# A change to a kernel

A Trainium2 kernel in raw Bass. Each change is traced through the code before it is run; then its result is given, and at the end why.

## The inputs

From the reference program:

~~~python
kernel_name = 'mk_flamingo_gated_d1_seqx_r4_f62d6f'
~~~

The reference program's inputs, by name, type and shape:

~~~text
x: float32 [16, 100, 512]
ctx_2048: float32 [16, 361, 512]
mask_BxS2_bf1: bool [16, 361]
g_xattn: float32 [1]
g_ffn: float32 [1]
L0_xattn_Wq: float32 [512, 512]
L0_xattn_Wk: float32 [512, 128]
L0_xattn_Wv: float32 [512, 128]
L0_xattn_Wo: float32 [512, 512]
L0_ffn_w_gate: float32 [2048, 512]
L0_ffn_w_up: float32 [2048, 512]
L0_ffn_w_down: float32 [512, 2048]
L0_ffn_ln_weight: float32 [2048]
~~~

## The kernel

This version passes the check below. Parts that the changes do not touch are left out, as marked.

~~~python
from contextlib import ExitStack
import concourse.bass as bass
from concourse import mybir
F32 = mybir.dt.float32
F32R = mybir.dt.float32r
BF16 = mybir.dt.bfloat16
U8 = mybir.dt.uint8
U16 = mybir.dt.uint16
ALU = mybir.AluOpType
ACT = mybir.ActivationFunctionType
AX_X = mybir.AxisListType.X
P = 128
B, SQ, D = 16, 100, 512
SK = 361
SKP = SK + 1
CT_BUFS = 3
G, HPG, DH = 4, 4, 32
H = G * HPG
HQ = HPG * SQ
C = D // P
CTW = C * SK + 1
F = 2048
FC = F // P
NJ = F // 512
T = B * SQ
NT, TAIL = T // P, T % P
KT = 121
KT_AT = [0, 120, 240]
KT_USED = [120, 120, 121]
UNITS = len(KT_AT) * G
PAIRS = H // 2
ROWS_S = 3 * DH + 5
ROWS = ROWS_S + 2
XG = 4
WCH = 3 * C
QCH = 1024
QN = WCH * F // QCH
MASKED = float(2 ** 100)
ROUND = float(1.5 * 2 ** 23)
MIDDLE = 2 ** 14
LN_EPS, Q_EPS, RMS_EPS = 1e-5, 1e-5, 1e-6
ABS_EARLY = 5
ABS_AT = {2: 5, 4: 6, 6: 7, 8: 8, 10: 9, 12: 10, 14: 11}
SCORES_AT = {8 + i: (i // 4, 2 * (i % 4)) for i in range(8)}
QK_STEPS = {5: 0, 9: 1, 13: 2}
SLOTS = 5
EARLY_SLOTS = 3
STORED_K = 2 * SKP * 4
QUANT_BYTES = QCH * 2
NORMALISE_BEHIND = {3: (0, 1), 5: (2,)}
O_TILES = (2, 3, 4, B)
BEHIND = {0: [("t", 2, 4)],
# ... lines 53 to 59 left out
def flamingo_block(nc, x, ctx_t, mask, gates, wq, wk, wv, wo, w_ffn, ln_w, alibi_q, alibi_k, eye, out):
    base = (nc.sbuf_base + 31) // 32 * 32
    place = [base]
    def at(offset, name, shape, dt):
        return nc.alloc_sbuf_tensor_at(name, shape, dt, offset=offset)
    def size(shape, dt):
        n = 2 if dt == BF16 else 4
        for s in shape[1:]:
            n *= s
        return (n + 31) // 32 * 32
    def new(name, shape, dt):
        t = at(place[0], name, shape, dt)
        place[0] += size(shape, dt)
        return t
    def over(start, *specs):
        got = []
        for name, shape, dt in specs:
            got.append(at(start, name, shape, dt))
            start += size(shape, dt)
        return got, start
    ident = new("ident", [P, P], F32)
# ... lines 81 to 116 left out
    assert e <= r_v
    abs_b = [over(r_o + i * size([P, XG, 2, HQ], F32R), (f"abs_b{i}", [P, F], F32))[0][0] for i in range(2)]
    abs_bufs = [abs_a0, abs_a1, *abs_b]
    (xl0, xl1, xt0), e = over(r_v, ("xl0", [P, C, HQ], F32R), ("xl1", [P, C, HQ], F32R), ("xt0", [SQ, XG, D], F32))
    assert e <= r_c
    (xh0, xt1), r_x = over(r_p, ("xh0", [P, C, HQ], F32R), ("xt1", [SQ, XG, D], F32))
    assert r_x <= end_a
    xh, xl = [xh0, xh1], [xl0, xl1]
    xt = [xt0, xt1]
    nm_q = new("nm_q", [SQ, 2 * H], F32R)
    nm_t = new("nm_t", [2 * H, SQ], F32R)
    row_max = [new(f"row_max{i}", [SQ, H], F32) for i in range(2)]
    inv_sum = new("inv_sum", [P, HQ], F32)
    sum_kept = new("sum_kept", [P, HQ], F32)
    ks.append(new("ks4", [ROWS, G, SKP], F32R))
    assert place[0] <= nc.sbuf_usable_end
    end_all = place[0]
    (aq_f,), e = over(r_x, ("aq_f", [ROWS, G, HQ], F32))
    (mask_u, mask_r), e = over(e, ("mask_u", [B, SK], U8), ("mask_r", [B, SK], F32R))
    assert e <= end_all
# ... lines 137 to 156 left out
    def cols(n):
        used[0] += n
        assert used[0] <= small.shape[1]
        return small[:, used[0] - n:used[0]]
# ... lines 161 to 178 left out
    q_scratch = nc.dram_tensor("q_scratch", [B, 2, P, HQ], F32, kind="Internal").ap()
    m_scratch = nc.dram_tensor("m_scratch", [B, SK], F32, kind="Internal").ap()
# ... lines 181 to 183 left out
    with ctx:
        def psum(name, shape):
            return ctx.enter_context(nc.psum_tensor(name, shape, F32))
        def sem(name):
            return ctx.enter_context(nc.semaphore(name))
        bank = [psum(f"bank{i}", [P, 512]) for i in range(4)]
        wide = [psum(f"wide{i}", [P, 2, 512]) for i in range(2)]
# ... lines 191 to 216 left out
        w_scale_set = sem("w_scale_set")
        quant_loaded = [sem(f"quant_loaded{i}") for i in range(2)]
        quant_step, quant_done = sem("quant_step"), sem("quant_done")
        ct_in = [sem(f"ct_in{i}") for i in range(CT_BUFS)]
        cth_ready, ctl_ready = sem("cth_ready"), sem("ctl_ready")
        k_done, v_done, v_ready = sem("k_done"), sem("v_done"), sem("v_ready")
        kh_ready, kl_ready = sem("kh_ready"), sem("kl_ready")
        qk_in = [sem(f"qk_in{i}") for i in range(SLOTS)]
        s_done, s_maxed = sem("s_done"), sem("s_maxed")
        nm_split, nm_turned, nm_ready, nm_in = sem("nm_split"), sem("nm_turned"), sem("nm_ready"), sem("nm_in")
        st_done, exp_done = sem("st_done"), sem("exp_done")
        pv_done, o_ready = sem("pv_done"), sem("o_ready")
        log_ready, inv_ready, newton_step = sem("log_ready"), sem("inv_ready"), sem("newton_step")
        o_copied = sem("o_copied")
        lnw_in = sem("lnw_in")
        halves_in = sem("halves_in")
        half_sums, halves_swapped = sem("half_sums"), sem("halves_swapped")
        first_rounded, second_rounded = sem("first_rounded"), sem("second_rounded")
        halves_whole, halves_turned = sem("halves_whole"), sem("halves_turned")
# ... lines 236 to 252 left out
        def pairs_loop(eng, first, count, step):
            with eng.Fori(0, count // 2) as i:
                for j in range(2):
                    step(i * 2 + (first + j), (first + j) % 2, i + (first + j) // 2)
        def abs_buffer(n):
            return n % 2 if n < ABS_EARLY else 2 + (n - ABS_EARLY) % 2
        def abs_count(n):
            return (n if n < ABS_EARLY else n - ABS_EARLY) // 2 + 1
        def turned_at(b):
            return wide[1][0:2 * H, 0, 400:400 + SQ] if b == 0 else bank[2][0:2 * H, 400:400 + SQ]
        def qk_count(b):
            return 96 * (b // SLOTS + 1)
        def ffn_steps(eng, step):
            for t in range(3):
                step(t, t % 2, t // 2)
            pairs_loop(eng, 3, 6, step)
            for t, rows in ((9, (P, P, P)), (10, (P, P, TAIL)), (11, (P, P, 0))):
                step(t, t % 2, t // 2, *rows)
        block = ctx.enter_context(nc.Block())
        @block.sync
        def _(sp):
            def load_x(s):
                if s >= 2:
                    sp.wait_ge(xt_done, (s - 1) * C)
                sp.dma_start(xt[s % 2][:, :, :], x[s * XG:(s + 1) * XG].rearrange("b q d -> q b d")).then_inc(x_in[s % 2], 16)
# ... lines 278 to 291 left out
            def store_q(s):
                sp.wait_ge(qh_ready, (s + 1) * HPG)
                sp.wait_ge(ql_ready, (s + 1) * HPG)
                for k in range(XG):
                    sp.dma_start(q_scratch[s * XG + k].rearrange("t p n -> p t n"),
                                 qhl[s % 2][:, k, :, :].bitcast(F32)).then_inc(q_stored[s % 2], 16)
            def load_ct(b):
                if b >= CT_BUFS:
                    sp.wait_ge(v_done, b - CT_BUFS + 1)
                    sp.wait_ge(ctl_ready, b - CT_BUFS + 1)
                sp.dma_start(ct[b % CT_BUFS][:, 0:C * SK], ctx_t[b].rearrange("(p c) s -> p (c s)", p=P)).then_inc(ct_in[b % CT_BUFS], 16)
            for s in range(B // XG):
                store_q(s)
                if s == 0:
                    sp.wait_ge(pads_set, 1)
                if s < CT_BUFS:
                    load_ct(s)
            def store_max(b):
                sp.wait_ge(nm_ready, b + 1)
                for part in range(2):
                    sp.dma_start(qs[b % SLOTS][ROWS_S + part:ROWS_S + part + 1, :, :].bitcast(F32).rearrange("p g (h q) -> p (g h) q", h=HPG),
                                 nm_t[H * part:H * part + H, :].bitcast(F32)).then_inc(nm_in, 16)
            def late_rows():
                for slot in range(EARLY_SLOTS, SLOTS):
                    for rows, src in ((qs[slot][96:101, :, :], qs[0][96:101, :, :]), (ks[slot][96:103, :, :], ks[0][96:103, :, :])):
                        sp.dma_start(rows.bitcast(F32), src.bitcast(F32)).then_inc(rows_in, 16)
            def load_qk(b):
                slot = b % SLOTS
                q, n = q_scratch[b:b + 1], "o t (d g) n -> (o t d) g n"
                for rows, src in ((qs[slot][0:2 * DH], q), (qs[slot][2 * DH:3 * DH], q[:, 0:1])):
                    sp.dma_start(rows.bitcast(F32), src.rearrange(n, g=G)).then_inc(qk_in[slot], 16)
                for third, part in enumerate((0, 0, 1)):
                    sp.dma_start(ks[slot][DH * third:DH * (third + 1)].bitcast(F32),
                                 k_all[:, b, part, :].bitcast(F32)).then_inc(qk_in[slot], 16)
                if b == EARLY_SLOTS:
                    store_max(1)
# ... lines 328 to 354 left out
            def load_xb(t, par, rows=P):
                if not (isinstance(t, int) and t < 2):
                    sp.wait_ge(x1_ready, t - 1)
                for r in range(0, P, rows):
                    sp.dma_start(xb[par][r:r + rows, :], x_rows[bass.ds(t * P, rows)]).then_inc(xb_in[par], 16)
# ... lines 360 to 367 left out
            def store_out(t, par, rows=P):
                sp.wait_ge(out_ready, t + 1)
                sp.dma_start(out_rows[bass.ds(t * P, rows)], ob[par][0:rows, :]).then_inc(out_stored[par], 16)
            def turn_y(t, rows=P):
                if not (isinstance(t, int) and t == 0):
                    sp.wait_ge(down_done, t)
                for n in range(2):
                    sp.wait_ge(y_whole[n], t + 1)
                    sp.dma_start_transpose(yq[:, 8 * n:8 * n + 8, 0:rows],
                                           y_int[0:rows, F // 2 * n:F // 2 * (n + 1)]).then_inc(y_turned[n], 16)
            def turn_xq(t, rows=P):
                sp.wait_ge(x_whole, t)
                if t >= 2:
                    sp.wait_ge(gu_done, (t - 1) * NJ)
                sp.dma_start_transpose(xq[t % 2][:, :, 0:rows], x_int[0:rows, :]).then_inc(xq_turned, 16)
            def turn_y_halves():
                sp.wait_ge(halves_whole, 2)
                sp.dma_start_transpose(yq_halves[:, :, :], y_int[:, 0:F // 2]).then_inc(halves_turned, 16)
# ... lines 386 to 407 left out
            def passed():
                pool.sem_inc(pool_passed, 1)
            def x_rstd(s, par, turn):
                pool.wait_ge(mv_done, (s + 1) * XG)
                passed()
                nc.gpsimd.tensor_scalar(var_eps[par][0:SQ, :], mv[par][0:SQ, 1:2 * XG:2], LN_EPS, None, ALU.add).then_inc(var_set, 1)
                pool.wait_ge(var_set, s + 1)
                nc.gpsimd.tensor_tensor(rstd[par][0:SQ, :], var_eps[par][0:SQ, :],
                                        minus_half[0:SQ, :].broadcast_to([SQ, XG]), ALU.pow).then_inc(rstd_set, 1)
# ... lines 417 to 422 left out
            def load_quant(n):
                nc.gpsimd.dma_start(quant_in[n % 2][:, :], w_ffn[n // 2, :, n % 2 * QCH:(n % 2 + 1) * QCH]).then_inc(quant_loaded[n % 2], 16)
# ... lines 425 to 442 left out
            def ln_rstd(t, rows=P):
                pool.wait_ge(ln_step, t * 2 + 2)
                passed()
                nc.gpsimd.tensor_scalar(f_ve[0:rows], f_mv[0:rows, 1:2], LN_EPS, None, ALU.add).then_inc(f_rstd_set, 1)
                pool.wait_ge(f_rstd_set, t * 2 + 1)
                nc.gpsimd.tensor_tensor(f_rstd[0:rows], f_ve[0:rows], minus_half[0:rows], ALU.pow).then_inc(f_rstd_set, 1)
            def o_low(t, rows=P):
                pool.wait_ge(oh_ready, t + 1)
                for r in range(0, P, rows):
                    op = nc.gpsimd.tensor_tensor(ol[:, :, r:r + rows], o_t[:, :, bass.ds(t * P, rows)], oh[:, :, r:r + rows].bitcast(F32),
                                                 ALU.subtract)
                op.then_inc(ol_ready, 1)
            def weigh(t, par, blocks, rows=P):
                for j in blocks:
                    if j == 0 and not (isinstance(t, int) and t < 2):
                        pool.wait_ge(y_whole[0], t - 1)
                        pool.wait_ge(y_whole[1], t - 1)
                    pool.wait_ge(h_done, t * NJ + (j + 1))
                    c = slice(512 * j, 512 * j + 512)
                    nc.gpsimd.tensor_tensor(z[par][0:rows, c], h[0:rows, c], lnw[0:rows, c], ALU.mult).then_inc(z_done, 1)
            def y_first(t, par, rows=P):
                pool.wait_ge(y_rounded, t * 2 + 1)
                if not (isinstance(t, int) and t == 0):
                    pool.wait_ge(y_turned[0], t * 16)
                passed()
                nc.gpsimd.tensor_scalar(y_int[0:rows, 0:F // 2], z[par][0:rows, 0:F // 2], -ROUND, 1.0, ALU.add, ALU.mult).then_inc(y_whole[0], 1)
            def rms(t, rows=P):
                pool.wait_ge(rms_sum_set, t + 1)
                passed()
                nc.gpsimd.tensor_scalar(f_var[0:rows], f_cc[0:rows], RMS_EPS, None, ALU.add).then_inc(rms_var_set, 1)
                pool.wait_ge(rms_var_set, t + 1)
                nc.gpsimd.tensor_tensor(f_r[0:rows], f_var[0:rows], minus_half[0:rows], ALU.pow).then_inc(rms_set, 1)
            def keep_x1(t, par, turn, rows=P):
                pool.wait_ge(x1_ready, t + 1)
                if not (isinstance(t, int) and t < 2):
                    pool.wait_ge(out_stored[par], turn * 16)
                passed()
                nc.gpsimd.tensor_copy(ob[par][0:rows, :], x1[par][0:rows, :]).then_inc(x1_kept, 1)
# ... lines 481 to 508 left out
        def _(act):
            def copy_high(dst, src, scale=1.0):
                return nc.scalar.activation(dst, src, ACT.Identity, scale=scale)
            def x_high(s):
                for c in range(C):
                    act.wait_ge(xt_done, s * C + (c + 1))
                    if c == 0 and s > 1:
                        act.wait_ge(q_done, (s - 1) * HPG)
                    copy_high(xh[s % 2][:, c, :], bank[c][:, 0:HQ]).then_inc(xh_ready, 1)
            def load_abs(n):
                if n >= 2 and n not in (ABS_EARLY, ABS_EARLY + 1):
                    act.wait_ge(abs_done, n - 1)
                if n in (ABS_EARLY, ABS_EARLY + 1):
                    act.wait_ge(q_stored[n - ABS_EARLY], 16 * (B // 2))
                buf = abs_buffer(n)
                act.dma_start(abs_bufs[buf][:, :], w_ffn[n]).then_inc(abs_loaded[buf], 16)
            def sum_abs(n):
                buf = abs_buffer(n)
                act.wait_ge(abs_loaded[buf], 16 * abs_count(n))
                nc.scalar.activation(abs_bufs[buf][:, :], abs_bufs[buf][:, :], ACT.Abs,
                                     accum_out=w_abs[:, n:n + 1]).then_inc(abs_done, 1)
            def q_high(s, heads):
                for h in heads:
                    act.wait_ge(q_done, s * HPG + (h + 1))
                    if h == 0 and s > 1:
                        act.wait_ge(q_stored[s % 2], 16 * XG * (s // 2))
                    copy_high(qhl[s % 2][:, :, 0, h * SQ:(h + 1) * SQ], bank4[h][:, 0:HQ].rearrange("p (b q) -> p b q", b=XG),
                              scale=float(DH) ** -0.5).then_inc(qh_ready, 1)
            def split_ctx(b):
                act.wait_ge(ct_in[b % CT_BUFS], 16 * (b // CT_BUFS + 1))
                if b >= 2:
                    act.wait_ge(k_done, b - 1)
                copy_high(cth[b % 2][:, :], ct[b % CT_BUFS][:, :]).then_inc(cth_ready, 1)
            act.wait_ge(wq_in, 16)
            copy_high(wq_h[:, :, :], wq_f[:, :, :]).then_inc(wq_high, 1)
            x_high(0)
            act.wait_ge(wkv_in, 32 * C)
            copy_high(wk_h[:, :, :], wk_f[:, :, :]).then_inc(wk_high, 1)
            act.wait_ge(const_in, 80)
            nc.scalar.activation(gate_t, gate_in, ACT.Tanh).then_inc(gate_done, 1)
# ... lines 549 to 565 left out
            def ctx_step(b):
                if b in ABS_AT and ABS_AT[b] + 1 < WCH:
                    load_abs(ABS_AT[b] + 1)
                if b + 1 < B:
                    split_ctx(b + 1)
                act.wait_ge(v_done, b + 1)
                copy_high(v_all[:, b, :], bank[2 + b % 2][0:KT, 0:3 * P]).then_inc(v_ready, 1)
                act.wait_ge(k_done, b + 1)
                copy_high(k_all[:, b, 0, :], bank[b % 2][:, 0:SKP]).then_inc(kh_ready, 1)
                if b == 12:
                    turned_max(0)
                if b in ABS_AT:
                    sum_abs(ABS_AT[b])
                if b == 0:
                    load_abs(ABS_EARLY)
            def exps(b, *units):
                for j in units:
                    act.wait_ge(st_done, b * UNITS + (j + 1))
                    if j % G == 0 and b > 0:
                        act.wait_ge(pv_done, b * 3 - (2 - j // G))
                    nc.scalar.activation(p_t[:, j, :], bank[j % 2][0:KT, 0:HQ], ACT.Exp).then_inc(exp_done, 1)
            def turned_max(b):
                act.wait_ge(nm_turned, b + 1)
                if b > 0:
                    act.wait_ge(nm_in, b * 32)
                copy_high(nm_t[:, :], turned_at(b)).then_inc(nm_ready, 1)
            def keep_pv(b):
                act.wait_ge(pv_done, b * 3 + 3)
                nc.scalar.activation(o_t[:, :, b * SQ:(b + 1) * SQ], bank[2][:, 0:HQ].rearrange("p (h q) -> p h q", h=HPG),
                                     ACT.Identity).then_inc(o_copied, 1)
            def keep_sums(b):
                if b > 0:
                    act.wait_ge(newton_step, b * 2 - 1)
                nc.scalar.activation(sum_kept[:, :], bank[3][:, 0:HQ], ACT.Identity).then_inc(o_copied, 1)
            def log_sums(b):
                act.wait_ge(o_copied, b * 2 + 2)
                if not (isinstance(b, int) and b == 0):
                    act.wait_ge(o_ready, b)
                nc.scalar.activation(log_sum[:, :], sum_kept[:, :], ACT.Ln).then_inc(log_ready, 1)
            def inverse_sums(b):
                act.wait_ge(log_ready, b + 1)
                nc.scalar.activation(inv_sum[:, :], log_sum[:, :], ACT.Exp, scale=-1.0).then_inc(inv_ready, 1)
            def o_high(t, rows=P):
                if isinstance(t, int) and t < 4:
                    act.wait_ge(o_ready, O_TILES[t])
                if not (isinstance(t, int) and t == 0):
                    act.wait_ge(wo_done, t)
                for r in range(0, P, rows):
                    op = copy_high(oh[:, :, r:r + rows], o_t[:, :, bass.ds(t * P, rows)])
                op.then_inc(oh_ready, 1)
            def xq_round(t, rows=P):
                act.wait_ge(scales_ready, t + 1)
                if isinstance(t, int) and t == 1:
                    act.wait_ge(first_turned, 1)
                elif not (isinstance(t, int) and t == 0):
                    act.wait_ge(x_whole, t - 1)
                nc.scalar.activation(xq_f[0:rows, :], xd[0:rows, :], ACT.Identity,
                                     bias=(round_mid if isinstance(t, int) and t == 0 else round_up)[0:rows],
                                     scale=f_s[0:rows]).then_inc(xq_rounded, 1)
            def xq_whole(t, rows=P):
                act.wait_ge(xq_rounded, t + 1)
                if not (isinstance(t, int) and t == 1):
                    act.wait_ge(xq_turned, (t - 1) * 16)
                nc.scalar.activation(x_int[0:rows, :], xq_f[0:rows, :], ACT.Identity, bias=minus_round[0:rows]).then_inc(x_whole, 1)
            def first_out():
                act.wait_ge(first_turned, 1)
                nc.scalar.activation(xq[0][:, :, :], wide[1][:, 0, :].bitcast(U16)[:, 0:C * P].rearrange("p (c n) -> p c n", c=C),
                                     ACT.Identity, bias=minus_mid).then_inc(first_ready, 1)
# ... lines 634 to 654 left out
            def last_attention_step():
                exps(B - 1, 4, 5)
                log_sums(B - 2)
                inverse_sums(B - 2)
                xq_round(0)
                exps(B - 1, 6, 7)
                first_out()
                exps(B - 1, 8, 9, 10, 11)
# ... lines 663 to 673 left out
            def silu(t, par, j, rows=P):
                if j == 0:
                    act.wait_ge(c_ready, t * 3 + 1)
                act.wait_ge(gu_done, t * NJ + (j + 1))
                if not (isinstance(t, int) and t == 0 and j < 2):
                    act.wait_ge(h_done, t * NJ + (j - 1))
                nc.scalar.activation(silu_g[j % 2][0:rows, :], wide[j % 2][0:rows, 0, :], ACT.Silu,
                                     scale=f_cg[par][0:rows]).then_inc(silu_done, 1)
            def square(t, n, rows):
                act.wait_ge(h_done, t * NJ + 2 * (n + 1))
                if not (isinstance(t, int) and t == 0 and n == 0):
                    act.wait_ge(sq_done, t * 2 + n)
                if n == 0 and not (isinstance(t, int) and t == 0):
                    act.wait_ge(rms_sum_set, t)
                nc.scalar.activation(sq_junk[0:rows, :], h[0:rows, F // 2 * n:F // 2 * (n + 1)], ACT.Square,
                                     accum_out=f_ssq[0:rows, n:n + 1]).then_inc(sq_done, 1)
            def y_round(t, par, n, rows=P):
                if n == 0:
                    act.wait_ge(qs_ready, t + 1)
                half = z[par][0:rows, F // 2 * n:F // 2 * (n + 1)]
                nc.scalar.activation(half, half, ACT.Identity, bias=round_up[0:rows],
                                     scale=f_qs[par][0:rows]).then_inc(y_rounded, 1)
            def y_second(t, par, rows=P):
                act.wait_ge(y_rounded, t * 2 + 2)
                if not (isinstance(t, int) and t == 0):
                    act.wait_ge(y_turned[1], t * 16)
                nc.scalar.activation(y_int[0:rows, F // 2:F], z[par][0:rows, F // 2:F], ACT.Identity,
                                     bias=minus_round[0:rows]).then_inc(y_whole[1], 1)
# ... lines 702 to 729 left out
            def square_halves(j):
                act.wait_ge(h_done, NT * NJ + (j + 1))
                if j == 0:
                    act.wait_ge(sq_done, NT * 2)
                    act.wait_ge(rms_sum_set, NT)
                c = slice(512 * j, 512 * j + 512)
                nc.scalar.activation(sq_junk[:, c], h[:, c], ACT.Square, accum_out=f_ssq[:, j:j + 1]).then_inc(half_sums, 1)
# ... lines 737 to 747 left out
        def _(dve):
# ... lines 749 to 768 left out
            def norm_x(s, par):
                dve.wait_ge(rstd_set, s + 1)
                for k in range(XG):
                    nc.vector.tensor_scalar(xt[par][:, k, :], xt[par][:, k, :], mv[par][0:SQ, 2 * k:2 * k + 1],
                                            rstd[par][0:SQ, k:k + 1], ALU.subtract, ALU.mult).then_inc(xn_ready, 1)
            def x_low(s):
                for c in range(C):
                    dve.wait_ge(xh_ready, s * C + c + 1)
                    nc.vector.tensor_tensor(xl[s % 2][:, c, :], bank[c][:, 0:HQ], xh[s % 2][:, c, :].bitcast(F32), ALU.subtract).then_inc(xl_ready, 1)
            def q_low(s, heads):
                for h in heads:
                    dve.wait_ge(qh_ready, s * HPG + h + 1)
                    nc.vector.scalar_tensor_tensor(
                        out=qhl[s % 2][:, :, 1, h * SQ:(h + 1) * SQ], in0=bank4[h][:, 0:HQ].rearrange("p (b q) -> p b q", b=XG),
                        scalar=float(DH) ** -0.5, in1=qhl[s % 2][:, :, 0, h * SQ:(h + 1) * SQ].bitcast(F32),
                        op0=ALU.mult, op1=ALU.subtract).then_inc(ql_ready, 1)
            def constant_rows(i):
                dve.wait_ge(const_in, 80)
                nc.vector.tensor_copy(qs[i][96:101, :, :], aq_f[96:101, :, :]).then_inc(alibi_set, 1)
                nc.vector.tensor_copy(ks[i][96:103, :, :], ak_f[96:103, :, :]).then_inc(alibi_set, 1)
            def ctx_low(b):
                dve.wait_ge(cth_ready, b + 1)
                nc.vector.tensor_tensor(ctl[b % 2][:, :], ct[b % CT_BUFS][:, :], cth[b % 2][:, :].bitcast(F32), ALU.subtract).then_inc(ctl_ready, 1)
            stats_x(0, 0)
            norm_x(0, 0)
            dve.wait_ge(wq_high, 1)
            nc.vector.tensor_tensor(wq_l[:, :, :], wq_f[:, :, :], wq_h[:, :, :].bitcast(F32), ALU.subtract).then_inc(wq_low, 1)
            x_low(0)
            stats_x(1, 1)
# ... lines 798 to 800 left out
            dve.wait_ge(wk_high, 1)
            nc.vector.tensor_tensor(wk_l[:, :, :], wk_f[:, :, :], wk_h[:, :, :].bitcast(F32), ALU.subtract).then_inc(wk_low, 1)
            for s in range(B // XG):
                q_low(s, (0, 1))
# ... lines 805 to 815 left out
            def ctx_step(b):
                if b + 1 < B:
                    ctx_low(b + 1)
                dve.wait_ge(kh_ready, b + 1)
                nc.vector.tensor_tensor(k_all[:, b, 1, :], bank[b % 2][:, 0:SKP], k_all[:, b, 0, :].bitcast(F32), ALU.subtract).then_inc(kl_ready, 1)
            def weight_sums():
                dve.wait_ge(abs_done, WCH)
                nc.vector.tensor_reduce(w_sum, w_abs.rearrange("p (m c) -> p m c", m=3), AX_X, ALU.add).then_inc(wstat, 1)
            def weight_scales():
                dve.wait_ge(w_total, 1)
                nc.vector.tensor_scalar(w_mean, bank[3][:, 400:403], 1.0 / (D * F), Q_EPS, ALU.mult, ALU.max).then_inc(wstat, 1)
                dve.wait_ge(wstat, 2)
                nc.vector.reciprocal(w_scale, w_mean).then_inc(w_scale_set, 1)
                nc.vector.tensor_scalar(w_g, w_mean[:, 0:1], 1.0 / 127.0, None, ALU.mult).then_inc(wstat, 1)
                nc.vector.tensor_scalar(w_u, w_mean[:, 1:2], 1.0 / 127.0, None, ALU.mult).then_inc(wstat, 1)
                dve.wait_ge(gate_done, 1)
                nc.vector.tensor_scalar(w_dg, w_mean[:, 2:3], gate_t[:, 1:2], 1.0 / 127.0, ALU.mult, ALU.mult).then_inc(wstat, 1)
            def largest_scores(b, u):
                dve.wait_ge(s_done, b * PAIRS + (u + 1))
                nc.vector.tensor_reduce(row_max[b % 2][:, 2 * u:2 * u + 2], wide[u % 2][0:SQ, :, 0:SK], AX_X, ALU.max).then_inc(s_maxed, 1)
            def split_max(b):
                dve.wait_ge(s_maxed, b * PAIRS + PAIRS)
                if b > 0:
                    dve.wait_ge(nm_turned, b)
                nc.vector.tensor_scalar(nm_q[:, 0:H], row_max[b % 2][:, :], -1.0, None, ALU.mult).then_inc(nm_split, 1)
                dve.wait_ge(nm_split, b * 2 + 1)
                nc.vector.scalar_tensor_tensor(out=nm_q[:, H:2 * H], in0=row_max[b % 2][:, :], scalar=-1.0,
                                               in1=nm_q[:, 0:H].bitcast(F32), op0=ALU.mult, op1=ALU.subtract).then_inc(nm_split, 1)
            def normalise(b, step):
                if step == 0:
                    dve.wait_ge(inv_ready, b + 1)
                    nc.vector.tensor_tensor(log_sum[:, :], sum_kept[:, :], inv_sum[:, :], ALU.mult).then_inc(newton_step, 1)
                elif step == 1:
                    dve.wait_ge(newton_step, b * 2 + 1)
                    nc.vector.scalar_tensor_tensor(out=log_sum[:, :], in0=log_sum[:, :], scalar=2.0, in1=inv_sum[:, :],
                                                   op0=ALU.subtract, op1=ALU.mult).then_inc(newton_step, 1)
                else:
                    dve.wait_ge(newton_step, b * 2 + 2)
                    o = o_t[:, :, bass.ds(b * SQ, SQ)]
                    nc.vector.scalar_tensor_tensor(out=o, in0=o, scalar=-1.0, in1=log_sum[:, :].rearrange("p (h q) -> p h q", h=HPG),
                                                   op0=ALU.mult, op1=ALU.mult).then_inc(o_ready, 1)
            for b in range(B):
                if b == B - 1:
                    weight_sums()
                ctx_step(b)
                if b == 1:
                    constant_rows(2)
                if b in SCORES_AT:
                    old, first = SCORES_AT[b]
                    for u in range(first, first + 2):
                        largest_scores(old, u)
                if b == 11:
                    split_max(0)
            def normalise_last():
                dve.wait_ge(o_copied, B * 2)
                nc.vector.reciprocal(inv_sum[:, :], sum_kept[:, :]).then_inc(newton_step, 1)
                dve.wait_ge(newton_step, B * 2 - 1)
                o = o_t[:, :, (B - 1) * SQ:B * SQ]
                nc.vector.tensor_tensor(o, o, inv_sum[:, :].rearrange("p (h q) -> p h q", h=HPG), ALU.mult).then_inc(o_ready, 1)
            split_max(1)
            weight_scales()
            for b in range(2, B):
                for u in range(PAIRS):
                    largest_scores(b, u)
                    if b >= 3:
                        for step in NORMALISE_BEHIND.get(u, ()):
                            normalise(b - 3, step)
                split_max(b)
                if b == 10:
                    dve.wait_ge(wo_high, 1)
                    nc.vector.tensor_tensor(wo_l[:, :, :], wo_f[:, :, :], wo_h[:, :, :].bitcast(F32), ALU.subtract).then_inc(wo_low, 1)
            def residual(t, par, turn, rows=P):
                r = slice(0, rows)
                dve.wait_ge(wo_done, t + 1)
                dve.wait_ge(xb_in[par], turn * 16 + (32 if isinstance(t, int) and t == NT else 16))
                if not (isinstance(t, int) and t < 2):
                    dve.wait_ge(x1_kept, t - 1)
                product = wide[t][:, t, :] if isinstance(t, int) and t < 2 else bank[0][:, :]
                nc.vector.scalar_tensor_tensor(out=x1[par][r, :], in0=product[r, :], scalar=gate_t[r, 0:1], in1=xb[par][r, :],
                                               op0=ALU.mult, op1=ALU.add).then_inc(x1_ready, 1)
            def x1_stats(t, par, rows=P):
                dve.wait_ge(x1_ready, t + 1)
                nc.vector.bn_stats(f_bn[0:rows], x1[par][0:rows, :]).then_inc(ln_step, 1)
            def x1_mean_var(t, rows=P):
                dve.wait_ge(ln_step, t * 2 + 1)
                dve.sem_inc(dve_passed, 1)
                nc.vector.bn_aggr(f_mv[0:rows], f_bn[0:rows]).then_inc(ln_step, 1)
            def center(t, par, rows=P):
                r = slice(0, rows)
                dve.wait_ge(ln_step, t * 2 + 2)
                if not (isinstance(t, int) and t == 0):
                    dve.wait_ge(xq_rounded, t)
                nc.vector.tensor_scalar(xd[r, :], x1[par][r, :], f_mv[r, 0:1], None, ALU.subtract).then_inc(xd_ready, 1)
            def xd_largest(t, rows=P):
                r = slice(0, rows)
                dve.wait_ge(xd_ready, t + 1)
                nc.vector.tensor_reduce(f_am[r], xd[r, :], AX_X, ALU.max, apply_absolute_value=True).then_inc(scale_step, 1)
            def xq_scales(t, par, rows=P):
# ... lines 914 to 918 left out
                nc.vector.reciprocal(f_inv[r], f_amc[r]).then_inc(scale_step, 1)
                nc.vector.tensor_scalar(f_cg[par][r], f_amc[r], w_g[r], None, ALU.mult).then_inc(c_ready, 1)
                dve.wait_ge(scale_step, t * 3 + 3)
                nc.vector.tensor_scalar(f_s[r], f_inv[r], f_rstd[r], 127.0, ALU.mult, ALU.mult).then_inc(scales_ready, 1)
            def h_factors(t, par, rows=P):
                r = slice(0, rows)
                nc.vector.tensor_scalar(f_c[par][r], f_amc[r], w_u[r], None, ALU.mult).then_inc(c_ready, 1)
                dve.wait_ge(c_ready, t * 3 + 2)
                nc.vector.tensor_scalar(f_c2[par][r], f_c[par][r], f_c[par][r], 1.0 / F, ALU.mult, ALU.mult).then_inc(c_ready, 1)
            def by_up(t, j, rows=P):
                r = slice(0, rows)
                dve.wait_ge(silu_done, t * NJ + (j + 1))
                if j == 0 and isinstance(t, int) and t == 0:
                    dve.wait_ge(st_done, B * UNITS)
                elif j == 0:
                    dve.wait_ge(z_done, t * NJ)
                    dve.wait_ge(sq_done, t * 2)
                nc.vector.tensor_tensor(h[r, 512 * j:512 * j + 512], silu_g[j % 2][r, :], wide[j % 2][r, 1, :], ALU.mult).then_inc(h_done, 1)
            def largest(t, par, n, rows=P):
                r = slice(0, rows)
                dve.wait_ge(z_done, t * NJ + 2 * (n + 1))
                nc.vector.tensor_reduce(f_zmax[r, n:n + 1], z[par][r, F // 2 * n:F // 2 * (n + 1)], AX_X, ALU.max,
                                        apply_absolute_value=True).then_inc(zmax_done, 1)
            def mean_square(t, par, rows=P):
                r = slice(0, rows)
                dve.wait_ge(sq_done, t * 2 + 2)
                dve.wait_ge(c_ready, t * 3 + 3)
                nc.vector.tensor_scalar(f_cc[r], f_ssq[r, 0:1], f_ssq[r, 1:2], f_c2[par][r], ALU.add, ALU.mult).then_inc(rms_sum_set, 1)
            def whole_largest(t, rows=P):
                r = slice(0, rows)
                dve.wait_ge(zmax_done, t * 2 + 2)
                nc.vector.tensor_reduce(f_zm[r], f_zmax[r], AX_X, ALU.max).then_inc(rms_step, 1)
            def h_scales(t, par, rows=P):
                r = slice(0, rows)
                n = t * 4
                dve.wait_ge(rms_set, t + 1)
                nc.vector.tensor_scalar(f_f[r], f_r[r], f_c[par][r], None, ALU.mult).then_inc(rms_step, 1)
                dve.wait_ge(rms_step, n + 2)
                nc.vector.tensor_scalar(f_ym[r], f_zm[r], f_f[r], Q_EPS, ALU.mult, ALU.max).then_inc(rms_step, 1)
                dve.wait_ge(rms_step, n + 3)
                nc.vector.reciprocal(f_yi[r], f_ym[r]).then_inc(rms_step, 1)
                nc.vector.tensor_scalar(f_dq[par][r], f_ym[r], w_dg[r], None, ALU.mult).then_inc(dq_ready, 1)
                dve.wait_ge(rms_step, n + 4)
                nc.vector.tensor_scalar(f_qs[par][r], f_yi[r], f_f[r], 127.0, ALU.mult, ALU.mult).then_inc(qs_ready, 1)
            def second_sublayer(t, par, rows=P):
                r = slice(0, rows)
                dve.wait_ge(down_done, t + 1)
                dve.wait_ge(x1_kept, t + 1)
                nc.vector.scalar_tensor_tensor(out=ob[par][r, :], in0=bank[1][r, :], scalar=f_dq[par][r], in1=ob[par][r, :],
                                               op0=ALU.mult, op1=ALU.add).then_inc(out_ready, 1)
# ... lines 969 to 990 left out
                by_up(t, 2, rows)
                largest(t, par, 0, rows)
                by_up(t, 3, rows)
                mean_square(t, par, rows)
                largest(t, par, 1, rows)
                whole_largest(t, rows)
                h_scales(t, par, rows)
                if not (isinstance(t, int) and t == 0):
                    second_sublayer(t - 1, 1 - par)
            residual(0, 0, 0)
            x1_stats(0, 0)
            nc.vector.tensor_copy(ident_b[:, :], ident[:, :]).then_inc(ident_set, 1)
            x1_mean_var(0)
            center(0, 0)
            xd_largest(0)
            xq_scales(0, 0)
            h_factors(0, 0)
            for step in range(3):
                normalise(B - 3, step)
# ... lines 1010 to 1018 left out
            def weigh_halves(j):
                dve.wait_ge(h_done, NT * NJ + (j + 1))
                if j == 0:
                    dve.wait_ge(halves_in, 32)
                    dve.wait_ge(y_whole[0], NT - 1)
                    dve.wait_ge(y_whole[1], NT - 1)
                c = slice(512 * j, 512 * j + 512)
                nc.vector.tensor_tensor(z[0][:, c], h[:, c], lnw_halves[:, c], ALU.mult).then_inc(z_done, 1)
            def halves_joined():
# ... lines 1028 to 1031 left out
                dve.wait_ge(halves_swapped, 1)
                nc.vector.tensor_tensor(f_ssq[:, 0:1], f_half[:, 0:1], bank[3][:, 0:1], ALU.add).then_inc(half_sums, 1)
                nc.vector.tensor_tensor(f_zm, f_half[:, 1:2], bank[3][:, 1:2], ALU.max).then_inc(rms_step, 1)
                dve.wait_ge(half_sums, 5)
                nc.vector.tensor_scalar(f_cc, f_ssq[:, 0:1], f_c2[0], None, ALU.mult).then_inc(rms_sum_set, 1)
            def round_halves():
                c = slice(512, 1024)
                dve.wait_ge(qs_ready, NT + 1)
                nc.vector.tensor_scalar(z[0][:, c], z[0][:, c], f_qs[0], ROUND, ALU.mult, ALU.add).then_inc(second_rounded, 1)
                dve.wait_ge(second_rounded, 1)
                dve.wait_ge(y_turned[0], NT * 16)
                nc.vector.tensor_scalar(y_int[:, c], z[0][:, c], -ROUND, 1.0, ALU.add, ALU.mult).then_inc(halves_whole, 1)
# ... lines 1044 to 1054 left out
        def _(pe):
            def three_pass(dst, pairs):
                last = len(pairs) * 3 - 1
                n = 0
                for (ah, al), (bh, bl) in pairs:
                    for a, b in ((ah, bh), (al, bh), (ah, bl)):
                        mm = nc.tensor.matmul(dst, a, b, start=(n == 0), stop=(n == last))
                        n += 1
                return mm
            def turn_x(s):
                for c in range(C):
                    for k in range(XG):
                        if c == 0:
                            pe.wait_ge(xn_ready, XG * s + k + 1)
                        if k == 0 and s > 0:
                            pe.wait_ge(xl_ready, C * (s - 1) + c + 1)
                        mm = nc.tensor.transpose(bank[c][:, k * SQ:(k + 1) * SQ], xt[s % 2][:, k, c * P:(c + 1) * P], ident[0:SQ, 0:SQ])
                    mm.then_inc(xt_done, 1)
# ... lines 1073 to 1089 left out
            def ctx_step(b):
                tile = ct[b % CT_BUFS]
                pe.wait_ge(ct_in[b % CT_BUFS], 16 * (b // CT_BUFS + 1))
                if b >= 2:
                    pe.wait_ge(v_ready, b - 1)
                for kt, k0 in enumerate(KT_AT):
                    for c in range(C):
                        mm = nc.tensor.matmul(bank[2 + b % 2][0:KT, kt * P:(kt + 1) * P], tile[:, c * SK + k0:c * SK + k0 + KT],
                                              wv_f[:, c, :], start=(c == 0), stop=(c == C - 1))
                mm.then_inc(v_done, 1)
                pe.wait_ge(ctl_ready, b + 1)
                if b >= 2:
                    pe.wait_ge(kl_ready, b - 1)
                three_pass(bank[b % 2][:, 0:SKP], [((wk_h[:, c, :], wk_l[:, c, :]),
                                                    (cth[b % 2][:, c * SK:c * SK + SKP], ctl[b % 2][:, c * SK:c * SK + SKP]))
                                                   for c in range(C)]).then_inc(k_done, 1)
            def weight_totals():
                pe.wait_ge(wstat, 1)
                pe.wait_ge(v_ready, B)
                nc.tensor.matmul(bank[3][:, 400:403], ones_all[:, :], w_sum, start=True, stop=True).then_inc(w_total, 1)
            def scores(b, u):
                if u == 0:
                    pe.wait_ge(qk_in[b % SLOTS], qk_count(b))
                if b > 0 or u > 1:
                    pe.wait_ge(s_maxed, b * PAIRS + (u - 1))
                if b == 1 and u == 1:
                    pe.wait_ge(nm_ready, 1)
                for k in range(2):
                    g, h = divmod(2 * u + k, HPG)
                    mm = nc.tensor.matmul(wide[u % 2][0:SQ, k, 0:SKP], qs[b % SLOTS][0:ROWS_S, g, h * SQ:(h + 1) * SQ],
                                          ks[b % SLOTS][0:ROWS_S, g, :], start=True, stop=True)
                mm.then_inc(s_done, 1)
            def scores_t(b, j):
                kt, g = divmod(j, G)
                if j == 0:
                    pe.wait_ge(nm_in, b * 32 + 32)
                    if b == 0:
                        pe.wait_ge(v_ready, B)
                        pe.wait_ge(kl_ready, B)
                if b > 0 or j > 1:
                    pe.wait_ge(exp_done, b * UNITS + (j - 1))
                nc.tensor.matmul(bank[j % 2][0:KT, 0:HQ], ks[b % SLOTS][:, g, KT_AT[kt]:KT_AT[kt] + KT], qs[b % SLOTS][:, g, :],
                                 start=True, stop=True).then_inc(st_done, 1)
            def values_and_sums(b, kt):
                n = KT_USED[kt]
                pe.wait_ge(exp_done, b * UNITS + G * (kt + 1))
                if kt == 0:
                    pe.wait_ge(nm_ready, min(b + 2, B))
                    if b > 0:
                        pe.wait_ge(o_copied, b * 2)
                for g in range(G):
                    nc.tensor.matmul(bank[2][32 * g:32 * g + 32, 0:HQ], v_all[0:n, b, kt * P + DH * g:kt * P + DH * (g + 1)],
                                     p_t[0:n, kt * G + g, :], start=(kt == 0), stop=(kt == 2), tile_position=(0, 32 * g))
                for g in range(G):
                    mm = nc.tensor.matmul(bank[3][32 * g:32 * g + 32, 0:HQ], ones_keys[0:n, :], p_t[0:n, kt * G + g, :],
                                          start=(kt == 0), stop=(kt == 2), tile_position=(0, 32 * g))
                mm.then_inc(pv_done, 1)
            def turn_maxima(b):
                pe.wait_ge(nm_split, b * 2 + 2)
                if b >= 2:
                    pe.wait_ge(o_copied, (b - 2) * 2 + 1)
                nc.tensor.transpose(turned_at(b), nm_q[:, :].bitcast(F32), ident[0:SQ, 0:SQ]).then_inc(nm_turned, 1)
            def behind(b, u):
                for kind, old, n in BEHIND[u]:
                    if not 0 <= b - old < B:
                        continue
                    if kind == "t":
                        scores_t(b - old, n)
                    elif kind == "pv":
                        values_and_sums(b - old, n)
                    elif b > old:
                        turn_maxima(b - old)
# ... lines 1162 to 1179 left out
            def attention_out(t, rows=P):
                pe.wait_ge(ol_ready, t + 1)
                if isinstance(t, int) and t == 0:
                    pe.wait_ge(wo_low, 1)
                    pe.wait_ge(s_maxed, B * PAIRS)
                elif isinstance(t, int) and t == 1:
                    pe.wait_ge(s_maxed, B * PAIRS)
                else:
                    pe.wait_ge(x1_ready, t)
                dst = wide[t][:, t, :] if isinstance(t, int) and t < 2 else bank[0][:, :]
                three_pass(dst[0:rows, :], [((oh[:, h, 0:rows], ol[:, h, 0:rows]), (wo_h[:, h, :], wo_l[:, h, :]))
                                                for h in range(HPG)]).then_inc(wo_done, 1)
            def first_turn_xq():
                pe.wait_ge(xq_rounded, 1)
                pe.wait_ge(nm_ready, B)
                pe.wait_ge(ident_set, 1)
                dst = wide[1][:, 0, :].bitcast(BF16)
                low = xq_f[:, :].bitcast(BF16)
                for c in range(C):
                    mm = nc.tensor.transpose(dst[:, c * P:(c + 1) * P], low[:, 2 * c * P:2 * (c + 1) * P:2], ident_b[:, :])
                mm.then_inc(first_turned, 1)
            def gate_up(t, par, blocks, rows=P):
                for j in blocks:
                    if j == 0 and isinstance(t, int) and t == 0:
# ... lines 1204 to 1269 left out
            def swap_halves():
                pe.wait_ge(half_sums, 4)
                for i in range(2):
                    mm = nc.tensor.matmul(bank[3][64 * i:64 * i + 64, 0:2], ident[:, 64 - 64 * i:128 - 64 * i], f_half[:, 0:2],
                                          start=True, stop=True, tile_position=(0, 64 * i))
                mm.then_inc(halves_swapped, 1)
# ... lines 1276 to 1294 left out
    def high(a):
        return (a.view(np.uint32) & np.uint32(0xFFFFF000)).view(np.float32)
# ... lines 1297 to 1305 left out
def kernel(x, ctx_2048, mask_BxS2_bf1, g_xattn, g_ffn, L0_xattn_Wq, L0_xattn_Wk, L0_xattn_Wv, L0_xattn_Wo,
# ... lines 1307 to 1311 left out
    def by_chunk(w):
        return np.asarray(w).reshape(-1, P, w.shape[-1]).transpose(1, 0, 2)
# ... lines 1314 to 1329 left out
    args = {name: nc.dram_tensor(name, a.shape, mybir.dt.from_np(a.dtype), kind="ExternalInput").ap()
            for name, a in given.items()}
    out = nc.dram_tensor("out", (B, SQ, D), F32, kind="ExternalOutput").ap()
# ... lines 1333 to 1336 left out
~~~

## The check

Each version is built for the chip and then run in the instruction-level simulator with its race detector on. The run must end, and the outputs must be finite and agree with the reference within bounds. A version can fail by a data race, a semaphore race, a deadlock, NaN or inf, wrong values, a read of memory that it has not written, or a refusal by the build. The simulator fills memory that was never written with NaN and refuses most reads of bytes that still belong to an earlier tile. The race detector takes semaphore waits and drains, with what follows from them, as order. Queue order serves between TensorE's matmuls and transposes, except in the row-tile case below; on another engine it does not order a compute instruction's write after an earlier compute instruction's read, whatever the distance. It also counts as data races, when nothing orders them, two engines on one PSUM bank and 32-partition quadrant, reads included; two matmuls from different row tiles of one tiling mode into one bank and quadrant; and two Pool instructions in which different Q7 cores both read or both write the same 16 partitions, the cores being counted from each operand's start partition. A wait on an engine's compute instruction covers its earlier compute instructions. Most reads of SBUF or PSUM bytes last written under another tensor's name are refused, padding included.

## Change 1, to the kernel above

~~~diff
--- before.py
+++ after.py
@@ -123,8 +123,8 @@
     assert r_x <= end_a
     xh, xl = [xh0, xh1], [xl0, xl1]
     xt = [xt0, xt1]
-    nm_q = new("nm_q", [SQ, 2 * H], F32R)
-    nm_t = new("nm_t", [2 * H, SQ], F32R)
+    nm_h = new("nm_h", [H, SQ], F32R)
+    nm_l = new("nm_l", [H, SQ], F32R)
     row_max = [new(f"row_max{i}", [SQ, H], F32) for i in range(2)]
     inv_sum = new("inv_sum", [P, HQ], F32)
     sum_kept = new("sum_kept", [P, HQ], F32)
@@ -223,7 +223,7 @@
         kh_ready, kl_ready = sem("kh_ready"), sem("kl_ready")
         qk_in = [sem(f"qk_in{i}") for i in range(SLOTS)]
         s_done, s_maxed = sem("s_done"), sem("s_maxed")
-        nm_split, nm_turned, nm_ready, nm_in = sem("nm_split"), sem("nm_turned"), sem("nm_ready"), sem("nm_in")
+        nm_turned, nm_high, nm_low, nm_in = sem("nm_turned"), sem("nm_high"), sem("nm_low"), sem("nm_in")
         st_done, exp_done = sem("st_done"), sem("exp_done")
         pv_done, o_ready = sem("pv_done"), sem("o_ready")
         log_ready, inv_ready, newton_step = sem("log_ready"), sem("inv_ready"), sem("newton_step")
@@ -259,7 +259,7 @@
         def abs_count(n):
             return (n if n < ABS_EARLY else n - ABS_EARLY) // 2 + 1
         def turned_at(b):
-            return wide[1][0:2 * H, 0, 400:400 + SQ] if b == 0 else bank[2][0:2 * H, 400:400 + SQ]
+            return wide[1][0:H, 0, 400:400 + SQ] if b == 0 else bank[2][0:H, 400:400 + SQ]
         def qk_count(b):
             return 96 * (b // SLOTS + 1)
         def ffn_steps(eng, step):
@@ -307,10 +307,10 @@
                 if s < CT_BUFS:
                     load_ct(s)
             def store_max(b):
-                sp.wait_ge(nm_ready, b + 1)
-                for part in range(2):
+                for part, (split, nm) in enumerate(((nm_high, nm_h), (nm_low, nm_l))):
+                    sp.wait_ge(split, b + 1)
                     sp.dma_start(qs[b % SLOTS][ROWS_S + part:ROWS_S + part + 1, :, :].bitcast(F32).rearrange("p g (h q) -> p (g h) q", h=HPG),
-                                 nm_t[H * part:H * part + H, :].bitcast(F32)).then_inc(nm_in, 16)
+                                 nm[:, :].bitcast(F32)).then_inc(nm_in, 16)
             def late_rows():
                 for slot in range(EARLY_SLOTS, SLOTS):
                     for rows, src in ((qs[slot][96:101, :, :], qs[0][96:101, :, :]), (ks[slot][96:103, :, :], ks[0][96:103, :, :])):
@@ -588,7 +588,7 @@
                 act.wait_ge(nm_turned, b + 1)
                 if b > 0:
                     act.wait_ge(nm_in, b * 32)
-                copy_high(nm_t[:, :], turned_at(b)).then_inc(nm_ready, 1)
+                copy_high(nm_h[:, :], turned_at(b), scale=-1.0).then_inc(nm_high, 1)
             def keep_pv(b):
                 act.wait_ge(pv_done, b * 3 + 3)
                 nc.scalar.activation(o_t[:, :, b * SQ:(b + 1) * SQ], bank[2][:, 0:HQ].rearrange("p (h q) -> p h q", h=HPG),
@@ -832,15 +832,15 @@
                 nc.vector.tensor_scalar(w_dg, w_mean[:, 2:3], gate_t[:, 1:2], 1.0 / 127.0, ALU.mult, ALU.mult).then_inc(wstat, 1)
             def largest_scores(b, u):
                 dve.wait_ge(s_done, b * PAIRS + (u + 1))
+                if b >= 2 and u == 0:
+                    dve.wait_ge(nm_turned, b - 1)
                 nc.vector.tensor_reduce(row_max[b % 2][:, 2 * u:2 * u + 2], wide[u % 2][0:SQ, :, 0:SK], AX_X, ALU.max).then_inc(s_maxed, 1)
-            def split_max(b):
-                dve.wait_ge(s_maxed, b * PAIRS + PAIRS)
+            def low_max(b):
+                dve.wait_ge(nm_high, b + 1)
                 if b > 0:
-                    dve.wait_ge(nm_turned, b)
-                nc.vector.tensor_scalar(nm_q[:, 0:H], row_max[b % 2][:, :], -1.0, None, ALU.mult).then_inc(nm_split, 1)
-                dve.wait_ge(nm_split, b * 2 + 1)
-                nc.vector.scalar_tensor_tensor(out=nm_q[:, H:2 * H], in0=row_max[b % 2][:, :], scalar=-1.0,
-                                               in1=nm_q[:, 0:H].bitcast(F32), op0=ALU.mult, op1=ALU.subtract).then_inc(nm_split, 1)
+                    dve.wait_ge(nm_in, b * 32)
+                nc.vector.scalar_tensor_tensor(out=nm_l[:, :], in0=turned_at(b), scalar=-1.0, in1=nm_h[:, :].bitcast(F32),
+                                               op0=ALU.mult, op1=ALU.subtract).then_inc(nm_low, 1)
             def normalise(b, step):
                 if step == 0:
                     dve.wait_ge(inv_ready, b + 1)
@@ -864,23 +864,23 @@
                     old, first = SCORES_AT[b]
                     for u in range(first, first + 2):
                         largest_scores(old, u)
-                if b == 11:
-                    split_max(0)
+                if b == 12:
+                    low_max(0)
             def normalise_last():
                 dve.wait_ge(o_copied, B * 2)
                 nc.vector.reciprocal(inv_sum[:, :], sum_kept[:, :]).then_inc(newton_step, 1)
                 dve.wait_ge(newton_step, B * 2 - 1)
                 o = o_t[:, :, (B - 1) * SQ:B * SQ]
                 nc.vector.tensor_tensor(o, o, inv_sum[:, :].rearrange("p (h q) -> p h q", h=HPG), ALU.mult).then_inc(o_ready, 1)
-            split_max(1)
             weight_scales()
             for b in range(2, B):
                 for u in range(PAIRS):
                     largest_scores(b, u)
+                    if u == 2:
+                        low_max(b - 1)
                     if b >= 3:
                         for step in NORMALISE_BEHIND.get(u, ()):
                             normalise(b - 3, step)
-                split_max(b)
                 if b == 10:
                     dve.wait_ge(wo_high, 1)
                     nc.vector.tensor_tensor(wo_l[:, :, :], wo_f[:, :, :], wo_h[:, :, :].bitcast(F32), ALU.subtract).then_inc(wo_low, 1)
@@ -997,6 +997,7 @@
                 h_scales(t, par, rows)
                 if not (isinstance(t, int) and t == 0):
                     second_sublayer(t - 1, 1 - par)
+            low_max(B - 1)
             residual(0, 0, 0)
             x1_stats(0, 0)
             nc.vector.tensor_copy(ident_b[:, :], ident[:, :]).then_inc(ident_set, 1)
@@ -1113,7 +1114,7 @@
                 if b > 0 or u > 1:
                     pe.wait_ge(s_maxed, b * PAIRS + (u - 1))
                 if b == 1 and u == 1:
-                    pe.wait_ge(nm_ready, 1)
+                    pe.wait_ge(nm_low, 1)
                 for k in range(2):
                     g, h = divmod(2 * u + k, HPG)
                     mm = nc.tensor.matmul(wide[u % 2][0:SQ, k, 0:SKP], qs[b % SLOTS][0:ROWS_S, g, h * SQ:(h + 1) * SQ],
@@ -1134,7 +1135,7 @@
                 n = KT_USED[kt]
                 pe.wait_ge(exp_done, b * UNITS + G * (kt + 1))
                 if kt == 0:
-                    pe.wait_ge(nm_ready, min(b + 2, B))
+                    pe.wait_ge(nm_low, min(b + 2, B))
                     if b > 0:
                         pe.wait_ge(o_copied, b * 2)
                 for g in range(G):
@@ -1145,10 +1146,12 @@
                                           start=(kt == 0), stop=(kt == 2), tile_position=(0, 32 * g))
                 mm.then_inc(pv_done, 1)
             def turn_maxima(b):
-                pe.wait_ge(nm_split, b * 2 + 2)
+                pe.wait_ge(s_maxed, b * PAIRS + PAIRS)
+                if b >= 1:
+                    pe.wait_ge(nm_low, b)
                 if b >= 2:
                     pe.wait_ge(o_copied, (b - 2) * 2 + 1)
-                nc.tensor.transpose(turned_at(b), nm_q[:, :].bitcast(F32), ident[0:SQ, 0:SQ]).then_inc(nm_turned, 1)
+                nc.tensor.transpose(turned_at(b), row_max[b % 2][:, :], ident[0:SQ, 0:SQ]).then_inc(nm_turned, 1)
             def behind(b, u):
                 for kind, old, n in BEHIND[u]:
                     if not 0 <= b - old < B:
@@ -1191,7 +1194,7 @@
                                                 for h in range(HPG)]).then_inc(wo_done, 1)
             def first_turn_xq():
                 pe.wait_ge(xq_rounded, 1)
-                pe.wait_ge(nm_ready, B)
+                pe.wait_ge(nm_low, B)
                 pe.wait_ge(ident_set, 1)
                 dst = wide[1][:, 0, :].bitcast(BF16)
                 low = xq_f[:, :].bitcast(BF16)
~~~

### Trace

1. The hunks in order.
 - Allocation: `nm_q` [100, 32] and `nm_t` [32, 100] become `nm_h` and `nm_l`, each [16, 100] F32R.
 - Semaphores: `nm_split` and `nm_ready` go; `nm_high` and `nm_low` come.
 - `turned_at`: 16 rows instead of 32, in `wide[1]` (b = 0) or `bank[2]`, columns 400:500.
 - `store_max`: each part waits for its own semaphore and reads its own tile.
 - `turned_max` (ACT): writes `nm_h` with scale -1.0 and increments `nm_high`.
 - DVE: `largest_scores` gains a wait on `nm_turned`; `split_max` becomes `low_max`, which reads PSUM and `nm_h` and writes `nm_l`.
 - DVE placement: `split_max(0)` at b == 11 becomes `low_max(0)` at b == 12; `split_max(1)` and `split_max(b)` go; `low_max(b - 1)` comes after u == 2; `low_max(B - 1)` comes before `residual(0, 0, 0)`.
 - PE: waits on `nm_ready` become waits on `nm_low`; `turn_maxima` waits on `s_maxed` and `nm_low` and transposes `row_max[b % 2]`.

2. Space. `nm_q` took 32*4 = 128 bytes and `nm_t` 400 rounded to 416, 544 together. The new pair takes 2*416 = 832, so growth is 288 bytes per partition. The total before it stands partly in omitted lines and cannot be formed. The overlay assertion `e <= end_all` only gains room.

3. Operand legality. `low_max` has `in0=turned_at(b)` in PSUM, `in1=nm_h` in SBUF and its output in SBUF, all on partitions 0 to 15. One PSUM tensor input is what the Trainium skill's PSUM page allows to a VectorE instruction. The transpose takes `row_max` [100, 16] F32 and gives [16, 100] at fp32, with a 100x100 identity. `rows*400` bytes from column 400 end at column 500 of 512, inside the bank. Nothing is refused here.

4. Values. ACT writes the rounded -max and DVE writes -max minus that rounded value, both [16, 100]. `store_max` formerly took rows 0:16 and 16:32 of `nm_t`; now it takes the two tiles whole. The destination of 16*100 elements is unchanged. The values agree.

5. `row_max` reuse. `largest_scores(b, 0)` for b >= 2 overwrites the buffer that `turn_maxima(b - 2)` reads. The wait `dve.wait_ge(nm_turned, b - 1)` is met by the increment of `turn_maxima(b - 2)`, number b - 1. For b = 2 that is 1, for b = 15 it is 14. Later pairs follow on the DVE queue behind that wait, so the write after read is ordered.

6. Bank 2, a middle trip b = 5. Question: can `low_max(5)` on DVE meet `keep_pv` on ACT or PE in `bank[2]`, quadrant 0? `turn_maxima(5)` waits for `o_copied >= 7`, which is `keep_pv(3)`. `values_and_sums(4, 0)` waits for `nm_low >= 6`, which is `low_max(5)`, so PE writes and `keep_pv(4)` come after it. ACT's own `turned_max(5)` precedes by `nm_high >= 6`. No overlap.

7. Reuse of `nm_h` and `nm_l`. ACT rewrites `nm_h` for b after `nm_in >= 32*b`, when both stores of b - 1 have landed. The low store of b - 1 waited for `nm_low >= b`, so DVE's read of `nm_h` is over as well. `low_max(b)` waits for the same `nm_in` value before it writes `nm_l`. `nm_in` reaches 32*b only with both parts complete, and the next store cannot start before `nm_high >= b + 1`. This closes.

8. The first trip, b = 0. It is the one whose transpose lies in `wide[1]`, and the place where `low_max(0)` stands must be traced. `SCORES_AT = {8 + i: (i // 4, 2 * (i % 4)) for i in range(8)}` gives 8: (0, 0), 9: (0, 2), 10: (0, 4), 11: (0, 6), 12: (1, 0), 13: (1, 2), 14: (1, 4), 15: (1, 6).
 In DVE's context loop the order at b = 12 is `ctx_step(12)`, then `for u in range(first, first + 2): largest_scores(old, u)`, then `if b == 12: low_max(0)`. With (1, 0) the inner loop runs `largest_scores(1, 0)` and `largest_scores(1, 1)`, both ahead of `low_max(0)`.

9. What `largest_scores(1, 1)` needs: `dve.wait_ge(s_done, b * PAIRS + (u + 1))` with PAIRS = 8, so `s_done >= 10`. Each printed `scores` call increments `s_done` once. Eight come from b = 0 and the ninth from `scores(1, 0)`; the tenth in the sequence is `scores(1, 1)`.

10. What `scores(1, 1)` needs: the printed branch `if b == 1 and u == 1: pe.wait_ge(nm_low, 1)`. The only printed increment of `nm_low` is at the end of `low_max`, and the first `low_max` call on the DVE is the one at b == 12. It sits behind `largest_scores(1, 1)` on one in-order queue. So DVE waits for `s_done` = 10, PE waits for `nm_low` = 1, and the instruction that would give it is behind DVE's wait.

11. Question: could `s_done` reach 10 without `scores(1, 1)`? The PE's calls in the context phase are in omitted lines. A later pair run first would leave the counts meaning other pairs; moreover `scores(1, 3)` would need `s_maxed >= 8 + 2 = 10`, which itself comes from `largest_scores(1, 1)`. Only `scores(1, 2)`, needing `s_maxed >= 9`, could be moved ahead, and nothing printed suggests that order. The wait stands.

12. Why the earlier text did not block: `nm_ready` was incremented by ACT's `turned_max(0)` in its own step 12, which needed `nm_turned` from PE and `nm_split` from DVE at b == 11, ahead of the b = 12 reductions. ACT's `turned_max(0)` needs nothing of DVE's step-12 score reductions. In the new text `nm_high` still reaches 1 this way, but PE now asks for `nm_low`.

13. The remaining trips. For b = 2, `low_max(1)` stands after `largest_scores(2, 2)`. It needs `nm_high >= 2`, hence `turn_maxima(1)`, whose place in `BEHIND` is omitted. `low_max(15)` before `residual(0, 0, 0)` precedes `first_turn_xq`, which waits for `nm_low >= 16`. The `x_low` and other bank users are unaffected. These do not release the block of step 10.

14. Weighing. No race, refusal or bad value was found in steps 2 to 7 ahead of the stop. The cycle of steps 8 to 10 holds on every schedule: DVE `largest_scores(1, 1)` -> PE `scores(1, 1)` -> DVE `low_max(0)` -> behind the first. The forecast is a deadlock in context step 12, with DVE at `s_done >= 10` and PE at `nm_low >= 1`.

Verdict before the run: it deadlocks (chance of passing: 3 in 100).

### Result

The version deadlocked.

~~~text
DeadlockException: Deadlock detected!
simulate(): machine quiescent with 23 timeline(s) still parked — deadlock:
  core 0 I-1377: parked on SemWait { wait: SyncWait { sync_type: semaphore, id: 156, ant_name: Some("v_done"), wait_mode: sem_ge_imm, wait_value: Some(14), wait_reg: None }, receive_overhead_ns: 8 }
  core 0 I-258: parked on SemWait { wait: SyncWait { sync_type: semaphore, id: 169, ant_name: Some("nm_low"), wait_mode: sem_ge_imm, wait_value: Some(1), wait_reg: None }, receive_overhead_ns: 0 }
  core 0 I-2621: parked on SemWait { wait: SyncWait { sync_type: semaphore, id: 165, ant_name: Some("s_done"), wait_mode: sem_ge_imm, wait_value: Some(10), wait_reg: None }, receive_overhead_ns: 7 }
[cut]
~~~

## Trying a fix

Steps 8 to 10 found this: `s_done` at 10 is DVE's `largest_scores(1, 1)`, and `nm_low` at 1 is PE's `scores(1, 1)`. A repair must issue `low_max(0)` between the two reductions of step 12. Keeping the PE wait protects the `wide[1]` read.

~~~diff
--- before.py
+++ after.py
@@ -864,7 +864,7 @@
                     old, first = SCORES_AT[b]
                     for u in range(first, first + 2):
+                        if b == 12 and u == 1:
+                            low_max(0)
                         largest_scores(old, u)
-                if b == 12:
-                    low_max(0)
             def normalise_last():
                 dve.wait_ge(o_copied, B * 2)
~~~

`low_max(0)` needs `nm_high >= 1`, which rests on `s_maxed >= 8` and not on `scores(1, 1)`, so `nm_low` can rise and free PE. No count or space changes. The remaining risk is `low_max(b - 1)` after `u == 2`: if the left-out part of `BEHIND` puts the values matmul waiting for `nm_low` ahead of `scores(b, 2)`, a second cycle shows. That placement is unseen, so a pass is likely but not sure. Chance of passing: 72 in 100.

The patched version passed the check.

The run confirms that `low_max(0)` between the two reductions breaks the cycle and that left-out `BEHIND` causes no second block; it was not run on a chip. This cures the fault and gives up nothing: `scores(1, 1)` already waits for `nm_low`. "A repair must issue" is too strong, since `low_max(0)` needs only `nm_high` ≥ 1 and could also precede `largest_scores(1, 0)`. The `nm_low` park may be SP's: `store_max(0)` waits for the same value.

## Why change 1 failed

The deciding rule comes from the code and message: one engine's stream stops at an unmet wait. The Trainium skill's hang page names unsatisfiable semaphore waits as a cause of hangs, so a chip would hang too (not run). In the starting kernel PE waited on `nm_ready`, which ACT incremented independently of DVE's step-12 reductions.

The trace in hindsight. The forecast was right. Steps 8 to 10 decided it, and they hold. Step 9 (the tenth `s_done` is `scores(1, 1)`) and step 11 (the order of PE's score calls) rested on left-out lines. The park on `s_done` ≥ 10, and the pass once `low_max(0)` alone was moved ahead of that wait, settle that doubt. Step 13 left open where `turn_maxima(1)` stands in `BEHIND`; the patched version keeps `low_max(1)` in the same place, so the simulator found no block there. Step 14 names no second fault.

To carry over. When the last read of a PSUM region moves to another engine and the semaphore that frees the region moves with it, check that this read is issued ahead of every wait on that engine that depends on the region's next writer, above all in the iteration where a schedule table crosses from one batch to the next.
